# Splitting the low-digit one-hot build of the degree histogram between the Vector and Scalar engines

A Trainium2 kernel in raw Bass, reviewed for correctness before it was run.

## The reference

~~~python
import numpy as np
import jax
import jax.numpy as jnp
def _softmax(x, axis=-1):
    return jax.nn.softmax(x, axis=axis)
def _gelu(x):
    return jax.nn.gelu(x, approximate=True)
def _silu(x):
    return jax.nn.silu(x)
def _sigmoid(x):
    return jax.nn.sigmoid(x)
def _layernorm(x, axis=-1, eps=1e-05):
    m = jnp.mean(x, axis=axis, keepdims=True)
    v = jnp.var(x, axis=axis, keepdims=True)
    return (x - m) / jnp.sqrt(v + eps)
def _scatter_add(tgt, idx, src, axis=0):
    return tgt.at[idx].add(src)
def _segment_sum(src, seg, n):
    return jax.ops.segment_sum(src, seg, n)
kernel_name = 'mk_gnn_resnorm_d2_gnn_r8_68098b'
def setup_inputs(seed: int=0):
    np.random.seed(seed)
    _w = jnp.asarray
    def _rec_inputs():
        import jax
        import jax.numpy as jnp
        _gk = jax.random.key(seed)
        x = -8.776e-05 + 1 * jax.random.normal(jax.random.fold_in(_gk, 1), (6250, 512), jnp.float32)
        src = jax.random.randint(jax.random.fold_in(_gk, 2), (100000,), 0, 6250, jnp.int32)
        dst = jnp.minimum((6250 * jax.random.uniform(jax.random.fold_in(_gk, 3), (100000,)) ** 2.0).astype(jnp.int32), 49999)
        _o = jnp.argsort(dst, stable=True)
        src = src[_o]
        dst = dst[_o]
        return (x, src, dst)
    x, src, dst = _rec_inputs()
    def _L0_gnn_setup():
        import jax, jax.numpy as jnp
        import numpy as np
        def _gcn_conv(x, edge_index, W, b):
            N = x.shape[0]
            loops = jnp.arange(N, dtype=edge_index.dtype)
            src = jnp.concatenate([edge_index[0], loops])
            dst = jnp.concatenate([edge_index[1], loops])
            deg = jax.ops.segment_sum(jnp.ones_like(dst, dtype=x.dtype), dst, num_segments=N)
            dinv = jnp.where(deg > 0, jax.lax.rsqrt(deg), 0.0)
            norm = dinv[src] * dinv[dst]
            xw = x @ W
            msgs = norm[:, None] * xw[src]
            out = jax.ops.segment_sum(msgs, dst, num_segments=N)
            return out + b
        key = jax.random.key(seed)
        ks = jax.random.split(key, 8)
        N, E = (1250, 20000)
        IN, OUT, TC = (512, 512, 256)
        x = jax.random.normal(ks[0], (N, IN), dtype=jnp.float32)
        t_emb = jax.random.normal(ks[1], (TC,), dtype=jnp.float32)
        edge_index = jax.random.randint(ks[2], (2, E), 0, N, dtype=jnp.int64)
        W = jax.random.normal(ks[3], (IN, OUT), dtype=jnp.float32) / np.sqrt(IN)
        b = jnp.zeros((OUT,), dtype=jnp.float32)
        Wt = jax.random.normal(ks[4], (TC, OUT), dtype=jnp.float32) / np.sqrt(TC)
        bt = jnp.zeros((OUT,), dtype=jnp.float32)
        return {'x': x, 't_emb': t_emb, 'edge_index': edge_index, 'W': W, 'b': b, 'Wt': Wt, 'bt': bt}
    _L0_gnn_all = _L0_gnn_setup()
    _L0_gnn_in = {k: v for k, v in _L0_gnn_all.items() if k in ('t_emb', 'W', 'b', 'Wt', 'bt')}
    del _L0_gnn_all
    def _L1_gnn_setup():
        import jax, jax.numpy as jnp
        import numpy as np
        N_NODES = 6250
        N_EDGES = 100000
        D_IN = 512
        D_OUT = 512
        def sage_conv(x, src, dst, Wl, Wr, b, num_nodes):
            msg = x[src]
            summed = jax.ops.segment_sum(msg, dst, num_segments=num_nodes)
            cnt = jax.ops.segment_sum(jnp.ones((src.shape[0],), dtype=x.dtype), dst, num_segments=num_nodes)
            mean = summed / jnp.maximum(cnt, 1.0)[:, None]
            return mean @ Wl.T + x @ Wr.T + b
        key = jax.random.key(seed)
        ks = jax.random.split(key, 8)
        s = 1.0 / np.sqrt(D_IN)
        x = jax.random.normal(ks[0], (N_NODES, D_IN), dtype=jnp.float32)
        edge_index = jax.random.randint(ks[1], (2, N_EDGES), 0, N_NODES, dtype=jnp.int64)
        Wl1 = jax.random.normal(ks[2], (D_OUT, D_IN), dtype=jnp.float32) * s
        Wr1 = jax.random.normal(ks[3], (D_OUT, D_IN), dtype=jnp.float32) * s
        b1 = jnp.zeros((D_OUT,), dtype=jnp.float32)
        Wl2 = jax.random.normal(ks[4], (D_IN, D_OUT), dtype=jnp.float32) * s
        Wr2 = jax.random.normal(ks[5], (D_IN, D_OUT), dtype=jnp.float32) * s
        b2 = jnp.zeros((D_IN,), dtype=jnp.float32)
        return {'x': x, 'edge_index': edge_index, 'Wl1': Wl1, 'Wr1': Wr1, 'b1': b1, 'Wl2': Wl2, 'Wr2': Wr2, 'b2': b2}
    _L1_gnn_all = _L1_gnn_setup()
    _L1_gnn_in = {k: v for k, v in _L1_gnn_all.items() if k in ('Wl1', 'Wr1', 'b1', 'Wl2', 'Wr2', 'b2')}
    del _L1_gnn_all
    return {'x': x, 'src': src, 'dst': dst, 'L0_gnn_t_emb': _L0_gnn_in['t_emb'], 'L0_gnn_W': _L0_gnn_in['W'], 'L0_gnn_b': _L0_gnn_in['b'], 'L0_gnn_Wt': _L0_gnn_in['Wt'], 'L0_gnn_bt': _L0_gnn_in['bt'], 'L1_gnn_Wl1': _L1_gnn_in['Wl1'], 'L1_gnn_Wr1': _L1_gnn_in['Wr1'], 'L1_gnn_b1': _L1_gnn_in['b1'], 'L1_gnn_Wl2': _L1_gnn_in['Wl2'], 'L1_gnn_Wr2': _L1_gnn_in['Wr2'], 'L1_gnn_b2': _L1_gnn_in['b2']}
def reference(x, src, dst, L0_gnn_t_emb, L0_gnn_W, L0_gnn_b, L0_gnn_Wt, L0_gnn_bt, L1_gnn_Wl1, L1_gnn_Wr1, L1_gnn_b1, L1_gnn_Wl2, L1_gnn_Wr2, L1_gnn_b2):
    import jax
    import jax.numpy as jnp
    def _L0_gnn_ref(x, t_emb, edge_index, W, b, Wt, bt):
        import jax, jax.numpy as jnp
        import numpy as np
        def _gcn_conv(x, edge_index, W, b):
            N = x.shape[0]
            loops = jnp.arange(N, dtype=edge_index.dtype)
            src = jnp.concatenate([edge_index[0], loops])
            dst = jnp.concatenate([edge_index[1], loops])
            deg = jax.ops.segment_sum(jnp.ones_like(dst, dtype=x.dtype), dst, num_segments=N)
            dinv = jnp.where(deg > 0, jax.lax.rsqrt(deg), 0.0)
            norm = dinv[src] * dinv[dst]
            xw = x @ W
            msgs = norm[:, None] * xw[src]
            out = jax.ops.segment_sum(msgs, dst, num_segments=N)
            return out + b
        h = _gcn_conv(x, edge_index, W, b)
        time_emb = t_emb @ Wt + bt
        return h + time_emb
    def _L1_gnn_ref(x, edge_index, Wl1, Wr1, b1, Wl2, Wr2, b2):
        import jax, jax.numpy as jnp
        import numpy as np
        N_NODES = 6250
        N_EDGES = 100000
        D_IN = 512
        D_OUT = 512
        def sage_conv(x, src, dst, Wl, Wr, b, num_nodes):
            msg = x[src]
            summed = jax.ops.segment_sum(msg, dst, num_segments=num_nodes)
            cnt = jax.ops.segment_sum(jnp.ones((src.shape[0],), dtype=x.dtype), dst, num_segments=num_nodes)
            mean = summed / jnp.maximum(cnt, 1.0)[:, None]
            return mean @ Wl.T + x @ Wr.T + b
        src, dst = (edge_index[0], edge_index[1])
        n = x.shape[0]
        h = sage_conv(x, src, dst, Wl1, Wr1, b1, n)
        h = jax.nn.relu(h)
        return sage_conv(h, src, dst, Wl2, Wr2, b2, n)
    edge_index = jnp.stack([src, dst])
    x = _layernorm(x + _L0_gnn_ref(x, L0_gnn_t_emb, edge_index, L0_gnn_W, L0_gnn_b, L0_gnn_Wt, L0_gnn_bt), axis=-1)
    x = _layernorm(x + _L1_gnn_ref(x, edge_index, L1_gnn_Wl1, L1_gnn_Wr1, L1_gnn_b1, L1_gnn_Wl2, L1_gnn_Wr2, L1_gnn_b2), axis=-1)
    return x
_drawn_inputs = setup_inputs
def setup_inputs(seed=0):
    import zlib
    import numpy as np
    out = dict(_drawn_inputs(seed))
    spreads = {'L0_gnn_b': (0.0, 0.1),
     'L0_gnn_bt': (0.0, 0.1),
     'L1_gnn_b1': (0.0, 0.1),
     'L1_gnn_b2': (0.0, 0.1)}
    factors = {}
    for name, (base, spread) in spreads.items():
        noise = np.random.default_rng([zlib.crc32(name.encode()), seed]).standard_normal(out[name].shape)
        drawn = base * np.exp(spread * noise) if base else spread * noise
        out[name] = jnp.asarray(drawn.astype(out[name].dtype))
    for name, factor in factors.items():
        out[name] = (out[name] * factor).astype(out[name].dtype)
    return out
~~~

## The kernel before

This version passed the check below.

Parts that the change does not touch are left out, as marked.

~~~python
import concourse.bass as bass
from concourse import mybir
from contextlib import ExitStack
def gnn_resnorm(nc, x, src, dst, t_emb, w0, b0, wt, bt, wl1t, wr1t, b1, wl2t, wr2t, b2, out):
    fp32, bf16 = mybir.dt.float32, mybir.dt.bfloat16
    i32, i16 = mybir.dt.int32, mybir.dt.int16
    ALU, ACT = mybir.AluOpType, mybir.ActivationFunctionType
    N, D = x.shape
    E = src.shape[0]
    P = 128
    T = -(-N // P)
    TAIL = N - (T - 1) * P
    KD = D // P
    KE = t_emb.shape[0] // P
    EPS = 1e-5
    H = P // 2
    WT = 2 * T
    WIN_BITS = 127
    assert WT + 1 <= WIN_BITS
    CH = 2
    GROUP = CH * P
    SLOTS = 8
    HR = 4
    FRONT = SLOTS * GROUP
    REAL = -(-(FRONT + E) // GROUP)
    NBLK = -(-REAL // SLOTS)
    NG = NBLK * SLOTS
    assert NBLK % 2 == 0
    STEP = 2 * FRONT
    NC = NG * CH
    QC = 8
    CQ = NC // QC
    NW = NG // HR
    assert NW < P
    SB = -(-NG // P)
    PR = 1
    SUMS = 2
    HID = 2
    LAG = 3
    FIN_AT, DEV_AT, NORM_AT = 3, 4, 6
    NL = 3
    EC = -(-E // P)
    CAP = 23
    NODE = 4
    DW = P // NODE
    KEYS = NODE * T
    CB = 4
    TX = T + 1
    WX = 2 * TX
    PAD = 20000
    MOST = FRONT + CAP * EC
    B0MAX = 2 * (MOST // STEP)
    CCOLS = -(-MOST // P) + CB
    CTILES = T + 3
    BATCH_BITS = 2 ** 11 - 1
    BLOCK_BITS = 255
    assert NL * NBLK <= BLOCK_BITS
    assert DW * (-(-CCOLS // CB) + 1) <= BATCH_BITS
    XL = 2 + -(-(T - 2) // 8)
    SORT_GAP, LOADS_GAP = 3600, 7600
    ROUNDS_PER_HALF, ROUNDS_PER_END = 4 / 3, 0.64
    assert MOST < 2 ** 15 and NW + 1 < P
    COUNT_BLOCKS = DW // 2
    BATCHES, AHEAD = 4, 2
    assert BATCHES == 2 * AHEAD
    DENSE_BLOCKS = -(-T // 2)
    OWN0 = 2 * DENSE_BLOCKS
    assert COUNT_BLOCKS + DENSE_BLOCKS + B0MAX < NBLK and OWN0 + 1 < CTILES
    GMAX = DW * (-(-CCOLS // CB) + 1)
    TWOS = [(t, min(2, T // 7 - t % (T // 7))) for t in range(T) if t % (T // 7) % 2 == 0]
    PAIRS = len(TWOS) // 7
    assert len(TWOS) == 7 * PAIRS
    HB = 34
    EPAD = NG * GROUP
    NB, BT = 7, T // 7
    assert EC % HB == 0 and NB * BT == T and EC // HB % 2 == 1
    assert CQ * QC == NC and CQ <= P and EPAD > FRONT + P * EC
    ctx = ExitStack()
    with ctx:
        def sb(name, shape, dt, scope=ctx):
            return scope.enter_context(nc.sbuf_tensor(name, shape, dt))
        def pb(name, shape, dt):
            return ctx.enter_context(nc.psum_tensor(name, shape, dt))
        def sem(name):
            return ctx.enter_context(nc.semaphore(name))
        src_rows = nc.dram_tensor("src_rows", [NG, GROUP], i32, kind="Internal").ap()
        dst_rows = nc.dram_tensor("dst_rows", [NG, GROUP], i32, kind="Internal").ap()
        table0 = nc.dram_tensor("table0", [T * P, D], fp32, kind="Internal").ap()
        rows32 = [nc.dram_tensor(f"rows32_{n}", [T * P, D], fp32, kind="Internal").ap() for n in range(1, NL)]
        tables = [table0] + rows32
        X = sb("X", [P, T, D], fp32)
        idx_tab = sb("idx_tab", [P, (NBLK + 2) * SLOTS * CH], i16)
        dst_tab = sb("dst_tab", [P, NC], i16)
        dst_end = sb("dst_end", [P, 2 * CH], fp32)
        win_base = sb("win_base", [P, WT + 2], fp32)
        ended = sb("ended", [1, 1 + NG], i32)
        halves = sb("halves", [1, 2 + NW], i32)
# ... lines 98 to 100 left out
        b_all = sb("b_all", [P, D], fp32)
        ones = sb("ones", [P, P], fp32)
        ident = sb("ident", [P, P], fp32)
        iota_row = sb("iota_row", [P, P], bf16)
        iota_key = sb("iota_key", [P, KEYS], bf16)
        zeros = sb("zeros", [P, P], bf16)
# ... lines 107 to 110 left out
        sqsum = sb("sqsum", [P, T], fp32)
        eps = sb("eps", [P, 1], fp32)
        unsorted = sb("unsorted", [1, 8], i32)
        start_blk = sb("start_blk", [1, 1], i32)
        counts = sb("counts", [P, CTILES, P], i16)
        cbuf = sb("cbuf", [P, P], fp32)
        lifted = sb("lifted", [P, 1], fp32)
        dense_first = sb("dense_first", [1, DW + 1], i32)
        dense_shift = sb("dense_shift", [1, DW + 1], i32)
        dense_seq = sb("dense_seq", [1, 2 * (DW + 1)], i32)
        key_base = sb("key_base", [P, DW + 1], fp32)
        idx_ring = sb("idx_ring", [P, 2 * SLOTS * CH], i32)
        early = ExitStack()
        dst_nat = sb("dst_nat", [P, EC], i32, early)
        dst_next = sb("dst_next", [P, EC], i32, early)
        late_ext = sb("late_ext", [P, EC], i32, early)
        dst_ext = sb("dst_ext", [P, EC], i32, early)
        dst_hi_i = sb("dst_hi_i", [P, EC], i32, early)
        dst_lo_i = sb("dst_lo_i", [P, EC], i32, early)
        dst_hi = sb("dst_hi", [P, EC], bf16, early)
        dst_lo = sb("dst_lo", [P, EC], bf16, early)
        iota_lo = sb("iota_lo", [P, P, HB], bf16, early)
        oh_lo = sb("oh_lo", [P, 2, P, HB], bf16, early)
        oh_hi = sb("oh_hi", [P, 2, TX, HB], bf16, early)
        falls = sb("falls", [P, EC], bf16, early)
        fall_sum = sb("fall_sum", [P, 1], fp32, early)
        hpad = sb("hpad", [1, EPAD - E - FRONT], i32, early)
        early.close()
        mid = ExitStack()
        dst_f = sb("dst_f", [P, NC], fp32, mid)
        ended_f = sb("ended_f", [P, SB * P], fp32, mid)
        assert 4 * NC <= 4 * SLOTS * CH * H
        stage = sb("stage", [P, 2, BT, D], fp32, mid)
        cnt = sb("cnt", [P, TX], fp32, mid)
        hist_rows = sb("hist_rows", [P, P], fp32, mid)
        deg = sb("deg", [P, T], fp32, mid)
        n_w = sb("n_w", [P, TX, 2], fp32, mid)
        end_w = sb("end_w", [P, WX], fp32, mid)
        grp_f = sb("grp_f", [P, 2, WX], fp32, mid)
        grp_i = sb("grp_i", [P, WT], i32, mid)
        grp_s = sb("grp_s", [P, WT], i32, mid)
        end_g = sb("end_g", [P, WT], fp32, mid)
        first_i = sb("first_i", [P, 2], i32, mid)
        first_f = sb("first_f", [P, 3], fp32, mid)
        iota_w = sb("iota_w", [P, WX], fp32, mid)
        iota_s = sb("iota_s", [P, SB], fp32, mid)
        pick = sb("pick", [P, SB + 2, WT], fp32, mid)
        ended_s = sb("ended_s", [P, SB], fp32, mid)
        ended_h = sb("ended_h", [P, 1], fp32, mid)
# ... lines 160 to 177 left out
        W = (W_left, W_right)
# ... lines 179 to 196 left out
        loads = ExitStack()
        loads_gap = sb("loads_gap", [P, LOADS_GAP], fp32, loads)
        src_nat = sb("src_nat", [P, QC, P], i32, loads)
        drow_nat = sb("drow_nat", [P, QC, P], i32, loads)
# ... lines 201 to 203 left out
        src_f = sb("src_f", [P, QC, P], fp32, loads)
        drow_f = sb("drow_f", [P, QC, P], fp32, loads)
        loads.close()
        raw = sb("raw", [P, SLOTS, CH, D], fp32)
        columns = ExitStack()
        src_i = sb("src_i", [P, CCOLS], i32, columns)
        part_i = sb("part_i", [P, CCOLS], i32, columns)
        columns.close()
        sources = ExitStack()
        oh_src = sb("oh_src", [P, BATCHES * P, CB], bf16, sources)
        sources.close()
        hbuf = sb("hbuf", [P, HID, D], fp32)
        selfT = sb("selfT", [P, D], fp32)
        selfbuf = sb("selfbuf", [P, D], fp32)
        sum_ps = pb("sum_ps", [P, SUMS * D], fp32)
        aggT_ps = pb("aggT_ps", [P, D], fp32)
        selfT_ps = pb("selfT_ps", [P, D], fp32)
        prod_ps = pb("prod_ps", [P, PR * D], fp32)
        root_ps = pb("root_ps", [P, D], fp32)
        iota_ps = pb("iota_ps", [P, D], fp32)
        dense_ps = pb("dense_ps", [P, D], fp32)
        hist_ps = root_ps
        dense_rng_ps = dense_ps
        tmp_ps = [prod_ps, sum_ps[:, D:2 * D], iota_ps, sum_ps[:, 0:D]]
        names = """edges_copied pad_made dst_loaded x_loaded consts_made oh_ready oh_used hist_done hist_copied hist_turned deg_made
            total_ps rows_loaded rows_cast src_ps dst_ps tabs_made loads_done bias_ps b0_made b0_all_ps bias_made x_biased ended_made
            staged_act staged_dve stage_stored0 stage_stored1 wl_loaded wr_loaded chain oh_made
            self_loaded sum_ready half_taken agg_ready aggT_done aggT_ready prod_ready prod_read next_made next_used
            own_added selfT_done selfT_ready root_ready root_added root_taken
            mean_ready squares_made rstd_ready norm_ready x_stored h_stored h_ready x_reloaded idx_copied
            out_stored start_made ranges_ps ranges_made c_made c_used c_ready c_taken cbuf_ready dense_done last_sum ended_ps ended_copied base_ps rel_made b_loaded end_copied b2_added slot_claimed x_tail_zero""".split()
        names += """order_read order_ps order_known sort_loaded sort_consts sort_oh_made sort_ranked sort_placed
            sort_counted sort_scattered sort_taken sort_read sort_made sort_done""".split()
        S = {n: sem(n) for n in names}
        slot_full = [sem(f"slot_full{n}") for n in range(SLOTS)]
        slot_read = [sem(f"slot_read{n}") for n in range(SLOTS)]
        block = ctx.enter_context(nc.Block())
        X2 = X[:, :, :].rearrange("p t d -> p (t d)")
        def tile_of_x(t1):
            return X2[:, bass.ds(t1 * D - D, D)]
        def free_again(n, L, uses):
            return L * (n == SLOTS - 1) + 1 + uses
        def rows_of(t1):
            return bass.ds((t1 % T) * P, P)
        def counts_read(L):
            return (0, OWN0, OWN0 + T + 2)[L]
        def first_block(eng):
            eng.wait_ge(S["start_made"], 1)
            return eng.value_load(start_blk[0:1, 0:1], min_val=0, max_val=B0MAX)
        def each_block(eng, b0, L, part, step=1):
            begin = (NBLK - b0) * L
            with eng.Fori(begin & BLOCK_BITS, begin + (NBLK - b0), step) as i:
                part(i, nc.s_assert_within(i + (b0 - begin), 0, NBLK - 1,
                                           skip_runtime_bounds_check_because="the blocks from the first one on"))
# ... lines 258 to 304 left out
        def load_columns(eng, buf, skip):
            for p0, p1 in ((0, P // 16 * 14), (P // 16 * 14, P - 1)):
                eng.dma_start(buf[p0:p1, :], dst[p0 * EC + skip:p1 * EC + skip].rearrange("(p c) -> p c", c=EC)
                              ).then_inc(S["dst_loaded"], 16)
            left = E - (P - 1) * EC - skip
            eng.dma_start(buf[P - 1:P, 0:left], dst[E - left:E].rearrange("(a c) -> a c", a=1)
                          ).then_inc(S["dst_loaded"], 16)
            eng.wait_ge(S["pad_made"], 1)
            eng.dma_start(buf[P - 1:P, left:EC], hpad[0:1, 0:EC - left]).then_inc(S["dst_loaded"], 16)
        @block.sync
        def _(sp):
            load_columns(sp, dst_nat, 0)
            full = E // GROUP * GROUP
            for rows, edges in ((src_rows, src), (dst_rows, dst)):
                flat = rows.rearrange("g e -> (g e)")
                sp.dma_start(flat[FRONT:FRONT + full].rearrange("(g e) -> g e", e=GROUP),
                             edges[0:full].rearrange("(g e) -> g e", e=GROUP)).then_inc(S["edges_copied"], 16)
                sp.dma_start(flat[FRONT + full:FRONT + E].rearrange("(a e) -> a e", a=1),
                             edges[full:E].rearrange("(a e) -> a e", a=1)).then_inc(S["edges_copied"], 16)
                sp.dma_start(flat[FRONT + E:EPAD].rearrange("(a e) -> a e", a=1),
                             hpad[0:1, 0:EPAD - E - FRONT]).then_inc(S["edges_copied"], 16)
                sp.dma_start(flat[0:FRONT].rearrange("(a g e) -> a g e", a=1, e=GROUP),
                             hpad[0:1, 0:GROUP].unsqueeze(1).to_broadcast([1, SLOTS, GROUP])).then_inc(S["edges_copied"], 16)
            sp.wait_ge(S["x_tail_zero"], 1)
            sp.dma_start(X[0:TAIL, T - 2, :], x[(T - 1) * P:N, :]).then_inc(S["x_loaded"], 16)
            sp.dma_start(X[:, T - 1, :], x[0:P, :]).then_inc(S["x_loaded"], 16)
            for a in range(0, T - 2, 8):
                many = min(8, T - 2 - a)
                sp.dma_start(X[:, a:a + many, :],
                             x[(a + 1) * P:(a + 1 + many) * P, :].rearrange("(t p) d -> p t d", p=P)
                             ).then_inc(S["x_loaded"], 16)
            sp.wait_ge(S["edges_copied"], 8 * 16)
            sp.wait_ge(S["order_known"], 1)
            with sp.If(sp.value_load(unsorted[0:1, 0:1], min_val=0, max_val=EPAD) > 0):
                sp.wait_ge(S["hist_done"], 1)
                for rows, buf in ((src_rows, sort_src), (dst_rows, sort_dst)):
                    flat = rows.rearrange("g e -> (g e)")
                    sp.dma_start(buf[:, :],
                                 flat[FRONT:FRONT + P * EC].rearrange("(p c) -> p c", p=P)).then_inc(S["sort_loaded"], 16)
                sp.wait_ge(S["sort_done"], 2)
            sp.nop()
# ... lines 346 to 404 left out
        def _(pool):
            nc.gpsimd.memset(hpad[0:1, :], PAD).then_inc(S["pad_made"], 1)
            nc.gpsimd.memset(X[:, T - 2, :], 0.0).then_inc(S["x_tail_zero"], 1)
            nc.gpsimd.memset(lifted[:, :], float(T * P))
# ... lines 409 to 423 left out
            nc.gpsimd.iota(iota_row[:, :], [[1, P]], base=0, channel_multiplier=0,
                           allow_small_or_imprecise_dtypes=True).then_inc(S["consts_made"], 1)
            pool.wait_ge(S["consts_made"], 1)
            nc.gpsimd.affine_select(out=lifted[:, :], in_=lifted[:, :], compare_op=ALU.is_ge, fill=0.0, base=-CAP,
                                    pattern=[[0, 1]], channel_multiplier=1)
            nc.gpsimd.affine_select(out=ident[:, :], in_=ident[:, :], compare_op=ALU.not_equal, fill=1.0, base=0,
                                    pattern=[[-1, P]], channel_multiplier=1).then_inc(S["consts_made"], 1)
            pool.wait_ge(S["hist_done"], 1)
            nc.gpsimd.iota(key_base[:, :], [[KEYS, DW + 1]], base=-P * T, channel_multiplier=0,
                           allow_small_or_imprecise_dtypes=True)
# ... lines 434 to 437 left out
            nc.gpsimd.iota(iota_s[:, :], [[P, SB]], base=0, channel_multiplier=1,
                           allow_small_or_imprecise_dtypes=True).then_inc(S["consts_made"], 1)
            pool.wait_ge(S["order_known"], 1)
            with pool.If(pool.value_load(unsorted[0:1, 0:1], min_val=0, max_val=EPAD) > 0):
                pool.wait_ge(S["edges_copied"], 8 * 16)
                nc.gpsimd.affine_select(out=before[:, :], in_=ones[:, :], compare_op=ALU.is_gt, fill=0.0, base=0,
                                        pattern=[[1, P]], channel_multiplier=-1)
# ... lines 445 to 462 left out
            for L in range(NL):
# ... lines 464 to 470 left out
                def gather(i, half):
                    pool.wait_ge(S["idx_copied"], i + 1)
                    for n in range(SLOTS):
                        pool.wait_ge(slot_read[n], i + free_again(n, L, 0))
                        pool.sem_inc(S["slot_claimed"], 1)
                        for j in range(CH):
                            at = (half * SLOTS + n) * CH + j
                            nc.gpsimd.indirect_dma_start(
                                out=raw[:, n, j, :], out_offset=None, in_=tables[L][:, :],
                                in_offset=bass.IndirectOffsetOnAxis(ap=idx_ring[:, at:at + 1], axis=0),
                            ).then_inc(slot_full[n], 16)
                def two_blocks(i, b):
                    gather(i, 0)
                    gather(i + 1, 1)
                each_block(pool, b0, L, two_blocks, 2)
        @block.vector
        def _(dve):
            v = nc.vector
            count = [0]
            def link(ins):
                count[0] += 1
                ins.then_inc(S["chain"], 1)
                dve.wait_ge(S["chain"], count[0])
            dve.sem_inc(S["prod_read"], PR + LAG)
            dve.sem_inc(S["agg_ready"], 1)
            dve.sem_inc(S["root_added"], 1 + LAG)
            dve.sem_inc(S["x_biased"], LAG)
            dve.sem_inc(S["mean_ready"], LAG)
            dve.sem_inc(S["rstd_ready"], LAG)
            dve.wait_ge(S["dst_loaded"], 16 * 8)
            dve.wait_ge(S["consts_made"], 2)
            link(v.tensor_scalar(late_ext[:, :], dst_nat[:, :], float(P), lifted[:, 0:1], ALU.is_lt, ALU.mult))
            link(v.tensor_tensor(dst_ext[:, :], dst_nat[:, :], late_ext[:, :], ALU.add))
            v.scalar_tensor_tensor(falls[:, :], dst_ext[:, :], 0.0, dst_next[:, :], ALU.add, ALU.is_gt,
                                   accum_out=fall_sum[:, :]).then_inc(S["order_read"], 1)
            v.tensor_scalar(dst_hi_i[:, :], dst_ext[:, :], 7, None, ALU.arith_shift_right)
            link(v.tensor_scalar(dst_lo_i[:, :], dst_ext[:, :], P - 1, None, ALU.bitwise_and))
            v.tensor_copy(dst_hi[:, :], dst_hi_i[:, :])
            link(v.tensor_copy(dst_lo[:, :], dst_lo_i[:, :]))
            dve.wait_ge(S["consts_made"], 1)
            dve.wait_ge(S["order_ps"], 1)
            v.tensor_copy(unsorted[0:1, 0:1], aggT_ps[0:1, 0:1]).then_inc(S["order_known"], 1)
            def one_hots(b, half):
                dve.wait_ge(S["oh_used"], b + 1)
                lo_b = dst_lo[:, bass.ds(b * HB, HB)].unsqueeze(1).to_broadcast([P, P, HB])
                hi_b = dst_hi[:, bass.ds(b * HB, HB)].unsqueeze(1).to_broadcast([P, TX, HB])
                v.tensor_tensor(oh_lo[:, half, :, :], iota_lo[:, :, :], lo_b, ALU.is_equal)
                v.tensor_tensor(oh_hi[:, half, :, :], iota_lo[:, 0:TX, :], hi_b,
                                ALU.is_equal).then_inc(S["oh_ready"], 1)
            with dve.Fori(0, EC // HB - 1, 2) as b:
                one_hots(b, 0)
                one_hots(b + 1, 1)
            one_hots(EC // HB - 1, 0)
            dve.wait_ge(S["hist_done"], 1)
            dve.wait_ge(S["edges_copied"], 8 * 16)
            v.tensor_copy(hist_rows[0:TX, :], hist_ps[0:TX, 0:P]).then_inc(S["hist_copied"], 1)
            dve.wait_ge(S["hist_turned"], 1)
            v.tensor_copy(deg[:, 0:T - 1], selfT_ps[:, 1:T])
            link(v.tensor_copy(cnt[:, :], selfT_ps[:, 0:TX]))
            link(v.tensor_tensor(deg[:, T - 1:T], cnt[:, 0:1], cnt[:, T:TX], ALU.add))
            v.tensor_scalar(dinv[:, :], deg[:, :], 1.0, None, ALU.add).then_inc(S["deg_made"], 1)
            link(v.tensor_scalar(rcnt[:, :], deg[:, :], 1.0, None, ALU.max))
            link(v.reciprocal(rcnt[:, :], rcnt[:, :]))
            dve.wait_ge(S["deg_made"], 2)
            v.reciprocal(dinv[:, :], dinv[:, :]).then_inc(S["deg_made"], 1)
            def group_starts():
                dve.wait_ge(S["total_ps"], 1)
                v.tensor_copy(n_w[:, :, 0], tmp_ps[0][:, 0:TX])
                link(v.tensor_copy(n_w[:, :, 1], tmp_ps[1][:, 0:TX]))
                n_of = n_w[:, :, :].rearrange("p t h -> p (t h)")
                link(v.tensor_tensor_scan(end_w[:, :], ones[:, 0:WX], n_of, 0.0, ALU.mult, ALU.add))
                link(v.tensor_scalar(grp_f[:, 0, :], end_w[:, :], float(FRONT), None, ALU.add))
                v.tensor_scalar(grp_f[:, 1, :], grp_f[:, 0, :], -1.0, None, ALU.add)
                link(v.tensor_copy(first_i[:, 0:1], grp_f[:, 0, 1:2]))
                link(v.tensor_tensor(grp_f[:, 0, :], grp_f[:, 0, :], n_of, ALU.subtract))
                link(v.tensor_scalar(first_i[:, 1:2], first_i[:, 0:1], STEP.bit_length() - 1, None, ALU.arith_shift_right))
                v.tensor_scalar(start_blk[:, :], first_i[0:1, 1:2], 2.0, None, ALU.mult).then_inc(S["start_made"], 1)
                v.tensor_scalar(first_f[:, 0:1], first_i[:, 1:2], float(2 * SLOTS), None, ALU.mult)
                link(v.tensor_scalar(first_f[:, 1:2], first_i[:, 1:2], float(2 * SLOTS // HR), None, ALU.mult))
                dve.wait_ge(S["consts_made"], 3)
            def sort_edges():
                dve.wait_ge(S["order_known"], 1)
                with dve.If(dve.value_load(unsorted[0:1, 0:1], min_val=0, max_val=EPAD) > 0):
                    dve.wait_ge(S["sort_loaded"], 32)
                    dve.wait_ge(S["sort_consts"], 1)
                    v.tensor_scalar(sort_tile_i[:, :], sort_dst[:, :], float(P), lifted[:, 0:1], ALU.is_lt,
                                    ALU.mult).then_inc(S["sort_made"], 1)
                    dve.wait_ge(S["sort_made"], 1)
                    v.tensor_tensor(sort_dst[:, :], sort_dst[:, :], sort_tile_i[:, :], ALU.add).then_inc(S["sort_made"], 1)
# ... lines 560 to 565 left out
                    v.tensor_scalar(sort_skip[:, :], sort_tile[:, :], float(WX), float(2 * EPAD), ALU.is_ge,
                                    ALU.mult).then_inc(S["sort_done"], 1)
                    dve.wait_ge(S["sort_done"], 1)
                    with dve.Fori(0, EC) as c:
                        col = bass.ds(c, 1)
                        v.tensor_scalar(sort_oh[:, :], iota_w[:, :], sort_tile[:, col], None,
                                        ALU.is_equal).then_inc(S["sort_oh_made"], 1)
                        v.tensor_copy(edge_val[:, 0:1], sort_src[:, col])
                        v.tensor_copy(edge_val[:, 1:2], sort_dst[:, col])
# ... lines 575 to 617 left out
            def biases():
                dve.wait_ge(S["bias_ps"], 1)
                dve.wait_ge(S["consts_made"], 2)
                v.tensor_copy(bin_row[0:1, :], selfT_ps[0:1, :]).then_inc(S["b0_made"], 1)
            def tile_end_counts():
# ... lines 623 to 641 left out
            def ranges():
# ... lines 643 to 669 left out
                v.scalar_tensor_tensor(dense_shift[:, :], dense_f[0:1, 4, :], float(-CB), dense_f[0:1, 5, :], ALU.mult,
                                       ALU.add).then_inc(S["ranges_made"], 1)
            dve.wait_ge(S["deg_made"], 3)
            dve.wait_ge(S["x_loaded"], 16 * XL)
            for n, (first, many) in enumerate(TWOS):
                b = first // BT
                if b >= 2 and first % BT == 0:
                    dve.wait_ge((S["stage_stored0"], S["stage_stored1"])[b % 2], 16 * PAIRS * (b // 2))
                if many == 2:
                    t = first + 1
                    v.tensor_scalar(stage[:, b % 2, t % BT, :], X[:, t, :], dinv[:, t:t + 1], None,
                                    ALU.mult).then_inc(S["staged_dve"], 1)
                if n == 1:
                    group_starts()
# ... lines 684 to 708 left out
            def dense_batch(w, g, shift):
# ... lines 710 to 714 left out
                v.scalar_tensor_tensor(
                    oh_key[:, bass.ds((g & (BATCHES - 1)) * KEYS, KEYS), :], iota_key[:, :].unsqueeze(2).to_broadcast([P, KEYS, CB]),
                    key_base[:, bass.ds(w, 1)], key[:, bass.ds(c, CB)].unsqueeze(1).to_broadcast([P, KEYS, CB]),
                    ALU.add, ALU.is_equal).then_inc(S["c_made"], 1)
            def count_edges(i, half):
                w = i * 2 + half
# ... lines 721 to 744 left out
            def finish(L, t1):
# ... lines 746 to 758 left out
                v.tensor_scalar(column(sums, t1), column(sums, t1), -1.0 / D, None,
                                ALU.mult).then_inc(S["mean_ready"], 1)
            def add_halves(L, w1, h):
                if h == 0:
# ... lines 763 to 782 left out
            def norm(L, t1):
# ... lines 784 to 787 left out
                v.tensor_scalar(tile_of_x(t1), tile_of_x(t1), column(sums, t1), column(root, t1), ALU.add,
                                ALU.mult).then_inc(S["norm_ready"], 1)
            def targets_of_end(L, end, base, half):
                g = dve.value_load(end_at[0:1, bass.ds(end, 1)], min_val=0, max_val=REAL - 1)
# ... lines 792 to 799 left out
            for L in range(NL):
# ... lines 801 to 817 left out
                def half_block(which, cols, read, times):
                    dve.wait_ge(read, times)
                    v.tensor_tensor(
                        oh[:, which * HR:(which + 1) * HR, :, :].rearrange("p n j e -> p (n j) e"),
                        iota_ps[:, 0:H].unsqueeze(1).to_broadcast([P, HR * CH, H]),
                        dst_rel[:, cols].unsqueeze(2).to_broadcast([P, HR * CH, H]),
                        ALU.is_equal).then_inc(S["oh_made"], 1)
                def groups(i, b):
                    ends = halves_before(mybir.EngineType.DVE, b)
# ... lines 827 to 850 left out
                    dve.wait_ge(S["x_reloaded"], 16 * T)
                if L > 0:
                    dve.wait_ge(S["b_loaded"], 16 * L)
                each_block(dve, b0, L, groups)
                if L == 1:
                    finish(L, T - 1)
                    finish(L, T)
                else:
                    norm(L, T - 2)
                    finish(L, T - 1)
                    norm(L, T - 1)
                    finish(L, T)
                    norm(L, T)
        @block.scalar
        def _(act):
            a = nc.scalar
            act.sem_inc(S["h_stored"], 16 * (HID + LAG))
            act.sem_inc(S["aggT_ready"], LAG)
            act.sem_inc(S["c_taken"], 2)
            act.sem_inc(S["squares_made"], LAG)
            act.sem_inc(S["root_taken"], LAG)
            load_columns(act, dst_next, 1)
            act.wait_ge(S["consts_made"], 1)
            a.activation(sqsum[:, 0:1], eps[:, 0:1], ACT.Sqrt)
            act.wait_ge(S["deg_made"], 1)
            a.activation(dinv[:, :], dinv[:, :], ACT.Sqrt).then_inc(S["deg_made"], 1)
            act.wait_ge(S["deg_made"], 3)
            act.wait_ge(S["x_loaded"], 16 * XL)
            def edge_tables():
                act.wait_ge(S["src_ps"], 1)
                a.activation(idx_tab[:, 0:4 * CQ], tmp_ps[0][:, 0:4 * CQ], ACT.Copy)
                a.activation(idx_tab[:, 4 * CQ:NC], tmp_ps[1][:, 0:NC - 4 * CQ], ACT.Copy).then_inc(S["tabs_made"], 1)
                act.wait_ge(S["dst_ps"], 1)
                a.activation(dst_f[:, 0:4 * CQ], tmp_ps[2][:, 0:4 * CQ], ACT.Copy)
                a.activation(dst_f[:, 4 * CQ:NC], tmp_ps[3][:, 0:NC - 4 * CQ], ACT.Copy).then_inc(S["tabs_made"], 1)
            for n, (first, many) in enumerate(TWOS):
                b = first // BT
                if b >= 2 and first % BT == 0:
                    act.wait_ge((S["stage_stored0"], S["stage_stored1"])[b % 2], 16 * PAIRS * (b // 2))
                a.activation(stage[:, b % 2, first % BT, :], X[:, first, :], ACT.Copy,
                             scale=dinv[:, first:first + 1]).then_inc(S["staged_act"], 1)
                if n == 12:
                    edge_tables()
            act.wait_ge(S["tabs_made"], 1)
            b0 = first_block(act)
            a.activation(idx_tab[:, NC:NC + 2 * SLOTS * CH], idx_tab[:, bass.ds(b0 * (SLOTS * CH), 2 * SLOTS * CH)],
                         ACT.Copy).then_inc(S["tabs_made"], 1)
            act.wait_ge(S["tabs_made"], 3)
            def next_indices(to_half, of_block):
# ... lines 900 to 902 left out
            def next_counts(t1):
                a.activation(cbuf[:, :], counts[:, :, :].rearrange("p t n -> p (t n)")[:, bass.ds(t1 * P - P, P)], ACT.Copy,
                             scale=1.0).then_inc(S["cbuf_ready"], 1)
            for blk in range(2):
                next_indices(blk, b0 + blk)
# ... lines 908 to 954 left out
            def deviation(L, t1):
# ... lines 956 to 961 left out
                a.activation(column(root, t1), column(sqsum, t1), ACT.Sqrt, scale=1.0 / D,
                             bias=eps[:, 0:1]).then_inc(S["root_taken"], 1)
            def rectify(L, t1):
                act.wait_ge(S["prod_read"], t1 + (T * L + PR + LAG))
                act.wait_ge(S["h_stored"], t1 * 16 + 16 * LAG)
                a.activation(hidden(t1), tile_of_x(t1), ACT.Relu).then_inc(S["h_ready"], 1)
            for L in range(NL):
# ... lines 969 to 1003 left out
                if L == 1:
                    act.wait_ge(S["root_ready"], T + 1)
                    act.dma_start(W[1][:, :, :], wr2t.rearrange("(k p) d -> p k d", p=P)).then_inc(S["wr_loaded"], 16)
                    act.wait_ge(S["root_added"], T + 1 + LAG)
                    act.dma_start(b_all[:, :], b2.rearrange("(a d) -> a d", a=1).to_broadcast([P, D])
                                  ).then_inc(S["b_loaded"], 16)
                    act.wait_ge(S["h_stored"], 16 * (1 + HID + LAG))
# ... lines 1011 to 1020 left out
                        act.wait_ge(S["dense_done"], OWN0)
                        next_counts(1)
                        take_own(1)
            act.wait_ge(S["self_loaded"], 16 * own_loads(3))
        @block.tensor
        def _(pe):
            mm = nc.tensor.matmul
            def clear(bank, cols):
                return mm(bank[:, 0:cols], zeros[:, :], zeros[:, 0:1].to_broadcast([P, cols]), start=True, stop=False,
                          skip_group_check=True)
            pe.sem_inc(S["oh_used"], 2)
            pe.sem_inc(S["c_used"], BATCHES)
            pe.sem_inc(S["aggT_done"], 1)
            pe.sem_inc(S["root_ready"], 1)
            for n in range(SLOTS - 1):
                pe.sem_inc(slot_read[n], 1)
            pe.sem_inc(S["next_used"], 2)
            pe.sem_inc(S["prod_ready"], LAG)
            pe.wait_ge(S["consts_made"], 2)
            pe.wait_ge(S["order_read"], 1)
            mm(aggT_ps[0:1, 0:1], fall_sum[:, :], ones[:, 0:1], start=True, stop=True).then_inc(S["order_ps"], 1)
            clear(hist_ps, P)
            def count(b, half):
                pe.wait_ge(S["oh_ready"], b + 1)
                for c in range(HB):
                    last = mm(hist_ps[0:TX, 0:P], oh_hi[:, half, :, c], oh_lo[:, half, :, c], start=False, stop=False,
                              skip_group_check=True)
                last.then_inc(S["oh_used"], 1)
            with pe.Fori(0, EC // HB - 1, 2) as b:
                count(b, 0)
                count(b + 1, 1)
            count(EC // HB - 1, 0)
            mm(hist_ps[:, 0:P], zeros[:, :], zeros[:, 0:P], start=False, stop=True,
               skip_group_check=True).then_inc(S["hist_done"], 1)
            pe.wait_ge(S["hist_copied"], 1)
            nc.tensor.transpose(selfT_ps[:, 0:TX], hist_rows[0:TX, :], ident[0:TX, 0:TX]).then_inc(S["hist_turned"], 1)
            pe.wait_ge(S["deg_made"], 1)
            for h in range(2):
                total = mm(tmp_ps[h][:, 0:TX], ones[h * H:(h + 1) * H, :], cnt[h * H:(h + 1) * H, :], start=True, stop=True)
            total.then_inc(S["total_ps"], 1)
            pe.wait_ge(S["consts_made"], 3)
            mm(dense_rng_ps[0:1, 0:DW + 1], cnt[:, 0:1], node_mask[:, :], start=True, stop=True).then_inc(S["ranges_ps"], 1)
            pe.wait_ge(S["order_known"], 1)
            with pe.If(pe.value_load(unsorted[0:1, 0:1], min_val=0, max_val=EPAD) > 0):
                clear(aggT_ps, WX)
                with pe.Fori(0, EC) as c:
                    pe.wait_ge(S["sort_oh_made"], c + 1)
                    mm(aggT_ps[:, 0:WX], before[:, :], sort_oh[:, :], start=False, stop=True,
                       skip_group_check=True).then_inc(S["sort_ranked"], 1)
# ... lines 1070 to 1084 left out
            pe.wait_ge(S["ended_copied"], 1)
            mm(hist_ps[:, 0:SB * P], ones[0:1, :], ended_f[0:1, :], start=True, stop=True).then_inc(S["base_ps"], 1)
            pe.wait_ge(S["loads_done"], 16 * (3 + 2 * KE))
            for k in range(KE):
                mm(selfT_ps[0:2, :], tcol[:, k, :], late_wt[:, k, :], start=(k == 0), stop=False)
            mm(selfT_ps[0:2, :], ones[0:2, 0:2], bin_row[0:2, :], start=False, stop=True).then_inc(S["bias_ps"], 1)
            pe.wait_ge(S["b0_made"], 1)
            mm(selfT_ps[:, :], ones[0:1, :], bin_row[0:1, :], start=True, stop=True).then_inc(S["b0_all_ps"], 1)
            pe.wait_ge(S["tabs_made"], 2)
            b0 = first_block(pe)
# ... lines 1095 to 1236 left out
_INS = ['x', 'src', 'dst', 'L0_gnn_t_emb', 'L0_gnn_W', 'L0_gnn_b', 'L0_gnn_Wt', 'L0_gnn_bt', 'L1_gnn_Wl1', 'L1_gnn_Wr1',
        'L1_gnn_b1', 'L1_gnn_Wl2', 'L1_gnn_Wr2', 'L1_gnn_b2']
_TRANSPOSED = ('L1_gnn_Wl1', 'L1_gnn_Wr1', 'L1_gnn_Wl2', 'L1_gnn_Wr2')
def build(nc, arrays):
    args = [nc.dram_tensor(f"in_{n}", arrays[f"in_{n}"].shape, mybir.dt.from_np(arrays[f"in_{n}"].dtype),
                           kind="ExternalInput").ap() for n in _INS]
    out = nc.dram_tensor("out_0", arrays["in_x"].shape, mybir.dt.float32, kind="ExternalOutput").ap()
# ... lines 1244 to 1256 left out
~~~

## The change

The degree histogram multiplies one-hot matrices of the high and low parts of each destination index, and the Vector engine built all of them while the Scalar engine stood idle. The change gives the last `LO_ACT` = 9 of every 34 low-part columns to the Scalar engine. It forms |l − lo| with `Abs` and a per-partition bias, then turns that into a one-hot with `Relu(1 − off)`. A new semaphore, `lo_made`, tells the Tensor engine when the Scalar engine's share of a batch is ready, and `LOADS_GAP` grows to keep the early loads clear of the two new buffers.

~~~diff
--- before.py
+++ after.py
@@ -56,9 +56,9 @@
     BLOCK_BITS = 255
     assert NL * NBLK <= BLOCK_BITS
     assert DW * (-(-CCOLS // CB) + 1) <= BATCH_BITS
     XL = 2 + -(-(T - 2) // 8)
-    SORT_GAP, LOADS_GAP = 3600, 7600
+    SORT_GAP, LOADS_GAP = 3600, 8360
     ROUNDS_PER_HALF, ROUNDS_PER_END = 4 / 3, 0.64
     assert MOST < 2 ** 15 and NW + 1 < P
     COUNT_BLOCKS = DW // 2
     BATCHES, AHEAD = 4, 2
@@ -69,9 +69,9 @@
     GMAX = DW * (-(-CCOLS // CB) + 1)
     TWOS = [(t, min(2, T // 7 - t % (T // 7))) for t in range(T) if t % (T // 7) % 2 == 0]
     PAIRS = len(TWOS) // 7
     assert len(TWOS) == 7 * PAIRS
-    HB = 34
+    HB, LO_ACT = 34, 9
     EPAD = NG * GROUP
     NB, BT = 7, T // 7
     assert EC % HB == 0 and NB * BT == T and EC // HB % 2 == 1
     assert CQ * QC == NC and CQ <= P and EPAD > FRONT + P * EC
@@ -131,8 +131,10 @@
         dst_lo = sb("dst_lo", [P, EC], bf16, early)
         iota_lo = sb("iota_lo", [P, P, HB], bf16, early)
         oh_lo = sb("oh_lo", [P, 2, P, HB], bf16, early)
         oh_hi = sb("oh_hi", [P, 2, TX, HB], bf16, early)
+        lo_neg = sb("lo_neg", [P, EC // HB, LO_ACT], fp32, early)
+        lo_off = sb("lo_off", [P, LO_ACT, P], bf16, early)
         falls = sb("falls", [P, EC], bf16, early)
         fall_sum = sb("fall_sum", [P, 1], fp32, early)
         hpad = sb("hpad", [1, EPAD - E - FRONT], i32, early)
         early.close()
@@ -224,9 +226,9 @@
         dense_ps = pb("dense_ps", [P, D], fp32)
         hist_ps = root_ps
         dense_rng_ps = dense_ps
         tmp_ps = [prod_ps, sum_ps[:, D:2 * D], iota_ps, sum_ps[:, 0:D]]
-        names = """edges_copied pad_made dst_loaded x_loaded consts_made oh_ready oh_used hist_done hist_copied hist_turned deg_made
+        names = """edges_copied pad_made dst_loaded x_loaded consts_made oh_ready oh_used lo_known lo_off_made lo_made hist_done hist_copied hist_turned deg_made
             total_ps rows_loaded rows_cast src_ps dst_ps tabs_made loads_done bias_ps b0_made b0_all_ps bias_made x_biased ended_made
             staged_act staged_dve stage_stored0 stage_stored1 wl_loaded wr_loaded chain oh_made
             self_loaded sum_ready half_taken agg_ready aggT_done aggT_ready prod_ready prod_read next_made next_used
             own_added selfT_done selfT_ready root_ready root_added root_taken
@@ -504,18 +506,20 @@
             v.scalar_tensor_tensor(falls[:, :], dst_ext[:, :], 0.0, dst_next[:, :], ALU.add, ALU.is_gt,
                                    accum_out=fall_sum[:, :]).then_inc(S["order_read"], 1)
             v.tensor_scalar(dst_hi_i[:, :], dst_ext[:, :], 7, None, ALU.arith_shift_right)
             link(v.tensor_scalar(dst_lo_i[:, :], dst_ext[:, :], P - 1, None, ALU.bitwise_and))
+            v.tensor_scalar(lo_neg[:, :, :], dst_lo_i[:, :].rearrange("p (b c) -> p b c", c=HB)[:, :, HB - LO_ACT:HB], -1.0, None,
+                            ALU.mult).then_inc(S["lo_known"], 1)
             v.tensor_copy(dst_hi[:, :], dst_hi_i[:, :])
             link(v.tensor_copy(dst_lo[:, :], dst_lo_i[:, :]))
             dve.wait_ge(S["consts_made"], 1)
             dve.wait_ge(S["order_ps"], 1)
             v.tensor_copy(unsorted[0:1, 0:1], aggT_ps[0:1, 0:1]).then_inc(S["order_known"], 1)
             def one_hots(b, half):
                 dve.wait_ge(S["oh_used"], b + 1)
-                lo_b = dst_lo[:, bass.ds(b * HB, HB)].unsqueeze(1).to_broadcast([P, P, HB])
+                lo_b = dst_lo[:, bass.ds(b * HB, HB - LO_ACT)].unsqueeze(1).to_broadcast([P, P, HB - LO_ACT])
                 hi_b = dst_hi[:, bass.ds(b * HB, HB)].unsqueeze(1).to_broadcast([P, TX, HB])
-                v.tensor_tensor(oh_lo[:, half, :, :], iota_lo[:, :, :], lo_b, ALU.is_equal)
+                v.tensor_tensor(oh_lo[:, half, :, 0:HB - LO_ACT], iota_lo[:, :, 0:HB - LO_ACT], lo_b, ALU.is_equal)
                 v.tensor_tensor(oh_hi[:, half, :, :], iota_lo[:, 0:TX, :], hi_b,
                                 ALU.is_equal).then_inc(S["oh_ready"], 1)
             with dve.Fori(0, EC // HB - 1, 2) as b:
                 one_hots(b, 0)
@@ -871,8 +875,24 @@
             act.sem_inc(S["root_taken"], LAG)
             load_columns(act, dst_next, 1)
             act.wait_ge(S["consts_made"], 1)
             a.activation(sqsum[:, 0:1], eps[:, 0:1], ACT.Sqrt)
+            act.wait_ge(S["lo_known"], 1)
+            act.sem_inc(S["lo_made"], 1)
+            def last_one_hots(b, half):
+                act.wait_ge(S["oh_used"], b + 1)
+                act.wait_ge(S["lo_made"], b + 1)
+                for c in range(LO_ACT):
+                    off = a.activation(lo_off[:, c, :], iota_row[:, :], ACT.Abs,
+                                       bias=lo_neg[:, bass.ds(b, 1), c:c + 1].rearrange("p b c -> p (b c)"))
+                off.then_inc(S["lo_off_made"], 1)
+                act.wait_ge(S["lo_off_made"], b + 1)
+                a.activation(oh_lo[:, half, :, HB - LO_ACT:HB].rearrange("p l c -> p c l"), lo_off[:, :, :], ACT.Relu,
+                             scale=-1.0, bias=ones[:, 0:1]).then_inc(S["lo_made"], 1)
+            with act.Fori(0, EC // HB - 1, 2) as b:
+                last_one_hots(b, 0)
+                last_one_hots(b + 1, 1)
+            last_one_hots(EC // HB - 1, 0)
             act.wait_ge(S["deg_made"], 1)
             a.activation(dinv[:, :], dinv[:, :], ACT.Sqrt).then_inc(S["deg_made"], 1)
             act.wait_ge(S["deg_made"], 3)
             act.wait_ge(S["x_loaded"], 16 * XL)
@@ -1041,8 +1061,9 @@
             mm(aggT_ps[0:1, 0:1], fall_sum[:, :], ones[:, 0:1], start=True, stop=True).then_inc(S["order_ps"], 1)
             clear(hist_ps, P)
             def count(b, half):
                 pe.wait_ge(S["oh_ready"], b + 1)
+                pe.wait_ge(S["lo_made"], b + 2)
                 for c in range(HB):
                     last = mm(hist_ps[0:TX, 0:P], oh_hi[:, half, :, c], oh_lo[:, half, :, c], start=False, stop=False,
                               skip_group_check=True)
                 last.then_inc(S["oh_used"], 1)
~~~

## The check

The check is the build for the chip, then a run in the instruction-level simulator with its race detector on. The run must end, and the outputs must be finite and agree with the reference within bounds. The ways it can end:

A. it passes
B. a data race: two accesses to the same memory (SBUF, PSUM or DRAM) that nothing orders, a PSUM bank conflict among them
C. a semaphore race: a wait that different increments can meet, or an increment or clear that is not ordered with a wait and can change what the wait sees
D. deadlock or hang: instructions wait on each other for ever, whether the build finds the cycle, the simulator stops, or the run times out
E. NaN or inf turns up in an output or on the way
F. wrong values: finite, but they differ from the reference by more than the check allows
G. a read of memory that was never written or still holds another tile's data, or an access out of bounds
H. the build refuses the kernel: no space, an operand or instruction that the hardware rules do not allow, or a check of the builder such as low-precision accumulation
I. the chip stops the program with an error

## The review, before the run

Sizes: T = 49, TX = 50, EC = 782, HB = 34, so there are 23 batches. The loops run b = 0, 2, …, 20 with two calls each, then batch 22.

**`lo_made`.** The Scalar engine adds 1 up front and each batch's `Relu` adds 1, so the value after batch b is b+2. The Tensor engine waits `b + 2`, which is exact. The Scalar engine waits `b + 1` before overwriting `lo_off`, so the previous `Relu` has finished reading. At b = 0 its own `sem_inc` satisfies the wait. The chain is serial, so no other increment can meet a wait.

**`lo_off_made`.** There is one increment per batch, on the ninth `Abs`, and the wait is `b + 1`. The first eight rely on in-order completion on one engine, as the existing `idx_tab` pair does. Safe.

**`oh_lo` reuse.** `oh_used` starts at 2 and rises once per batch. Batch b's half was last read by batch b−2, after which the value is b+1. Both writers wait `b + 1`. Safe.

**Two writers of `oh_lo`.** The Vector engine writes columns 0:25 and the Scalar engine 25:34 of the same rows. Nothing orders them, but the bytes are disjoint. The Tensor engine waits on `oh_ready` and `lo_made` before reading. This is clean if overlap is judged by exact bytes. A detector that took a strided access as one span would object.

**`lo_neg`.** Its input `dst_lo_i` is linked first, and `lo_known` orders the result before the Scalar engine reads it. Entry [b, c] is column 34b + 25 + c, which matches output column 25 + c. All 23 × 9 entries are written.

**Constants.** `iota_row` carries the first `consts_made` increment, and the Scalar engine waits for 1. `ones` is not visibly written. It must come from the Pool block before that increment, because the Tensor engine uses it after count 2 and nothing visible between counts 1 and 2 writes it.

**Deadlock.** After `lo_known` the Scalar engine needs only the Tensor engine's `oh_used`, which starts at 2. `lo_known` needs all eight `dst_loaded` transfers, and the Scalar engine issues its four before waiting. There is no cycle.

**Reuse of the early region.** `hist_done` follows the last `lo_made` wait (24), so the visible writers of `mid` that wait for `hist_done` also follow the Scalar engine's last access.

**Numerics.** Differences are integers up to 127, exact in bf16. `Relu(1 − off)` is exactly 1 or 0. The affine `func(scale * in + bias)` is what the Trainium skill's "ScalarE: Activation LUTs" page states. That page also lists abs and relu as filler in every table set.

**Operands.** The output view "p l c -> p c l" is a plain three-dimensional pattern. The bias merges two size-one dims with a register offset; b+1 stays below 23. The Vector engine already takes `key_base[:, bass.ds(w, 1)]` as a scalar pointer. A builder refusal over merging strides 9 and 1 is possible but unlikely.

**Least trusted place: `LOADS_GAP`.** `lo_neg` takes 828 bytes and `lo_off` 2304, 3132 together. The gap grows by 760 words, 3040 bytes. `src_nat` therefore loses at least 92 bytes of clearance over the live part of the early region. Its load can apparently run during the histogram, since the visible wait before it is `order_known`.

`falls`, `fall_sum` and `hpad` (about 2976 bytes) come after the new buffers. They are finished by `order_known` and `edges_copied`, so overlapping those is harmless. Only `lo_off` and what lies below it must stay clear. The base of `loads` is in omitted lines, so this cannot be closed. A value like 8360, rather than a round 8400, suggests it was computed from the layout. Estimated space at the top of SBUF also suffices.

Chances: A 75%, B 9%, C 2%, D 2%, E 1%, F 2%, G 2%, H 6%, I 1%.

Forecast: A

## The result

The version passed the check. It also gave the right result on a Trainium2 chip.

## An earlier try

An earlier version of this change failed with a data race:

~~~text
RaceCondition: Single-core race (core 0)
WRITE(lo_off) without proper synchronization with prior op READ(lo_off) which is Activation instruction #15, but this WRITE is only synchronized with Activation instructions through #14.
Prior Instruction I-3273 : ACT Activation wait:S[lo_off_made]>=R[Activation_tmp_3206] out=[dt.bfloat16@oh_lo_set+25:[[8704, 128], [1, 9], [34, 128]]] in=[dt.bfloat16@lo_off_set:[[1152, 128], [1, 1152]], dt.float32@ones_set:[[128, 128], [1, 1]], -1, 0] func=ActivationFunctionType.Relu  update:S[lo_made]++1
Current Instruction I-3283 : ACT Activation out=[dt.bfloat16@lo_off_set:[[1152, 128], [1, 128]]] in=[dt.bfloat16@iota_row_set:[[128, 128], [1, 128]], dt.float32@lo_neg_set:R[Activation_tmp_3281][[207, 128], [1, 1]], 1, 0] func=ActivationFunctionType.Abs 
  F
~~~

From that version to this one:

~~~diff
--- before.py
+++ after.py
@@ -871,20 +871,22 @@
             act.sem_inc(S["h_stored"], 16 * (HID + LAG))
             act.sem_inc(S["aggT_ready"], LAG)
             act.sem_inc(S["c_taken"], 2)
             act.sem_inc(S["squares_made"], LAG)
             act.sem_inc(S["root_taken"], LAG)
             load_columns(act, dst_next, 1)
             act.wait_ge(S["consts_made"], 1)
             a.activation(sqsum[:, 0:1], eps[:, 0:1], ACT.Sqrt)
             act.wait_ge(S["lo_known"], 1)
+            act.sem_inc(S["lo_made"], 1)
             def last_one_hots(b, half):
                 act.wait_ge(S["oh_used"], b + 1)
+                act.wait_ge(S["lo_made"], b + 1)
                 for c in range(LO_ACT):
                     off = a.activation(lo_off[:, c, :], iota_row[:, :], ACT.Abs,
                                        bias=lo_neg[:, bass.ds(b, 1), c:c + 1].rearrange("p b c -> p (b c)"))
                 off.then_inc(S["lo_off_made"], 1)
                 act.wait_ge(S["lo_off_made"], b + 1)
                 a.activation(oh_lo[:, half, :, HB - LO_ACT:HB].rearrange("p l c -> p c l"), lo_off[:, :, :], ACT.Relu,
                              scale=-1.0, bias=ones[:, 0:1]).then_inc(S["lo_made"], 1)
             with act.Fori(0, EC // HB - 1, 2) as b:
                 last_one_hots(b, 0)
@@ -1054,19 +1056,19 @@
                 pe.sem_inc(slot_read[n], 1)
             pe.sem_inc(S["next_used"], 2)
             pe.sem_inc(S["prod_ready"], LAG)
             pe.wait_ge(S["consts_made"], 2)
             pe.wait_ge(S["order_read"], 1)
             mm(aggT_ps[0:1, 0:1], fall_sum[:, :], ones[:, 0:1], start=True, stop=True).then_inc(S["order_ps"], 1)
             clear(hist_ps, P)
             def count(b, half):
                 pe.wait_ge(S["oh_ready"], b + 1)
-                pe.wait_ge(S["lo_made"], b + 1)
+                pe.wait_ge(S["lo_made"], b + 2)
                 for c in range(HB):
                     last = mm(hist_ps[0:TX, 0:P], oh_hi[:, half, :, c], oh_lo[:, half, :, c], start=False, stop=False,
                               skip_group_check=True)
                 last.then_inc(S["oh_used"], 1)
             with pe.Fori(0, EC // HB - 1, 2) as b:
                 count(b, 0)
                 count(b + 1, 1)
             count(EC // HB - 1, 0)
             mm(hist_ps[:, 0:P], zeros[:, :], zeros[:, 0:P], start=False, stop=True,
~~~

## Which parts matter

Each of these was run through the same check:

- the change without its part at lines 60 to 60 (from `SORT_GAP, LOADS_GAP = 3600, 7600`) of the kernel before: passed the check
- the change without its part at lines 508 to 508 (from `v.tensor_copy(dst_hi[:, :], dst_hi_i[:, :])`) of the kernel before: deadlocked ("DeadlockException: Deadlock detected! / simulate(): machine quiescent with 44 timeline(s) still parked — deadlock: /   core 0 I-105: parked on SemWait { wait: SyncWait { sync_type: semaphore, id: 127, ant_name: Some("staged_act"), wait_mode: sem_ge_imm, wait_value: Some(1), wait_reg: None }, receive_overhead_ns: 0 }")
- the change without its part at lines 875 to 1045 (from `act.wait_ge(S["deg_made"], 1)`) of the kernel before: read memory that it had not written, or went out of bounds ("RuntimeError: Attempt to read data for sbuf tensor oh_lo (id: 47) accessed memory that's uninitialized")

## Why

The change holds because two reuse cycles, one over `oh_lo` and one over the single `lo_off`, each have their own wait, and the counts match on all 23 batches (782 / 34).

**`lo_off`, where the earlier try failed.** There is one buffer for all batches. In each batch nine `Abs` instructions write it and one `Relu` reads it. The forward order is `act.wait_ge(S["lo_off_made"], b + 1)`, met by the increment on the ninth `Abs`. The backward order, from this batch's `Relu` to the next batch's first `Abs`, is `act.wait_ge(S["lo_made"], b + 1)`.

The earlier try lacked that backward wait and failed with a data race. The tool named a WRITE of `lo_off` by an `Abs` against a prior READ by the `Relu`, "only synchronized with Activation instructions through #14", while the reader is #15. So program order on the Scalar engine did not count as ordering.

Nor did `act.wait_ge(S["oh_used"], b + 1)` help. `oh_used` starts at 2, so batch 1 passes it before any counting matmul. For later batches the value b + 1 shows that the Tensor engine finished batch b−2, which says nothing about the `Relu` of batch b−1.

**The shifted count.** The fix uses `act.sem_inc(S["lo_made"], 1)` so that batch 0 can pass its own wait. After the `Relu` of batch b the value is then b + 2, and the Tensor engine's wait had to move from `b + 1` to `b + 2`. Leaving it at `b + 1` would let the seed stand in for the first `Relu` and put the reader one batch early (not run).

**`oh_lo`.** The Vector engine writes columns 0:25 and the Scalar engine 25:34 of the same half. The bytes are disjoint, and the pass shows that the detector accepts the interleaved strides. Both wait for `oh_used` at b + 1, so batch b−2 has been read from that half. The Tensor engine waits for both shares through `oh_ready` and `lo_made`.

With the part at lines 875 to 1045 left out, the simulator reported a read of uninitialised `oh_lo`. The Vector engine alone no longer fills the nine columns.

**`lo_neg`.** It is made after the linked `dst_lo_i` and released by `lo_known`. With that part left out, the kernel deadlocked. The Scalar engine's `act.wait_ge(S["lo_known"], 1)` then has no producer, and it stands before the staging loop whose instructions increment `staged_act`. The printed waiter, parked on `staged_act` at 1, is downstream of it.

**Early memory.** The last `lo_made` wait is for 24, ahead of `hist_done`. The visible Vector writers of the `mid` buffers wait for `hist_done`, so they come after the Scalar engine's last use of `lo_neg` and `lo_off`.

**Numbers.** The differences are integers from 0 to 127 in size, exact in bf16, and `Relu` of 1 minus them is 1 or 0.

**`LOADS_GAP`.** The change with the old value 7600 also passed, so this check does not need the growth. The evidence does not say why: the old gap may still clear the live buffers, or lines left out may order the loads. Whether the larger gap avoids an overlap under other timing is not settled.

## On a chip

A simulator pass leaves open whether the chip's table evaluation of `Abs` and `Relu` gives exact integers. The Trainium skill's "ScalarE: Activation LUTs" page says tables are generated to an error budget, 1 ULP for relu and abs, and this version gave the right result on a Trainium2 chip.

## The review in hindsight

The forecast was right. The deciding step was the `lo_made` paragraph: "The Scalar engine waits `b + 1` before overwriting `lo_off`, so the previous `Relu` has finished reading." That is the very edge the earlier try lacked, and the review also checked the `b + 2` that the initial increment forces on the Tensor engine.

It left the interleaved writers of `oh_lo` conditional on byte-exact overlap, which the pass settles in favour of the change.

It named `LOADS_GAP` as the least trusted place, because the printed lines could not close it; the run with the old value 7600, 3040 bytes less clearance, passed too. The place that had failed was the single `lo_off` buffer, in the earlier try without the backward wait, and the review had already closed that place. That the gap's base lies in lines left out is no fault of the review.

## What to carry to other kernels

When work moves to another engine through a scratch buffer with one slot, look for the wait from the last reader back to the next writer, even if both run on the same engine; the race detector here did not accept program order. A wait on a downstream consumer that starts with two credits does not cover a single-slot buffer. When a semaphore is seeded so that the first trip can pass, recount every other wait on it.
